# Split-precision matmul pass order, later waits on the low halves, and a spare PSUM region for the last groups' side products

A Trainium2 kernel in raw Bass, reviewed for correctness before it was run.

## The reference

~~~python
import numpy as np
import jax
import jax.numpy as jnp
def _softmax(x, axis=-1):
    return jax.nn.softmax(x, axis=axis)
def _gelu(x):
    return jax.nn.gelu(x, approximate=True)
def _silu(x):
    return jax.nn.silu(x)
def _sigmoid(x):
    return jax.nn.sigmoid(x)
def _layernorm(x, axis=-1, eps=1e-05):
    m = jnp.mean(x, axis=axis, keepdims=True)
    v = jnp.var(x, axis=axis, keepdims=True)
    return (x - m) / jnp.sqrt(v + eps)
def _scatter_add(tgt, idx, src, axis=0):
    return tgt.at[idx].add(src)
def _segment_sum(src, seg, n):
    return jax.ops.segment_sum(src, seg, n)
kernel_name = 'mk_adj_ffn_d1_adj_r2_c61a5a'
def setup_inputs(seed: int=0):
    np.random.seed(seed)
    _w = jnp.asarray
    def _rec_inputs():
        import jax
        import jax.numpy as jnp
        _gk = jax.random.key(seed)
        x = -0.0002928 + 1 * jax.random.normal(jax.random.fold_in(_gk, 1), (8, 1024, 128), jnp.float32)
        _a = jax.random.bernoulli(jax.random.fold_in(_gk, 2), 0.00195312, (8, 1024, 1024))
        _a = jnp.logical_or(_a, jnp.swapaxes(_a, -1, -2))
        _a = jnp.logical_or(_a, jnp.eye(1024, dtype=bool))
        adj = _a.astype(jnp.int32)
        return (x, adj)
    x, adj = _rec_inputs()
    def _L0_gnn_setup():
        import jax, jax.numpy as jnp
        import numpy as np
        NEG_INF = -1000000000.0
        LEAKY_SLOPE = 0.2
        key = jax.random.key(seed)
        k1, k2, k3, k4 = jax.random.split(key, 4)
        B, N, D_in, D_out = (8, 1024, 128, 128)
        x = jax.random.normal(k1, (B, N, D_in), dtype=jnp.float32)
        adj_matrix = jax.random.randint(k2, (B, N, N), 0, 2, dtype=jnp.int32)
        W = jax.random.normal(k3, (D_out, D_in), dtype=jnp.float32) / np.sqrt(D_in)
        a = jax.random.normal(k4, (1, 2 * D_out), dtype=jnp.float32) / np.sqrt(2 * D_out)
        return {'x': x, 'adj_matrix': adj_matrix, 'W': W, 'a': a}
    _L0_gnn_all = _L0_gnn_setup()
    _L0_gnn_in = {k: v for k, v in _L0_gnn_all.items() if k in ('W', 'a')}
    del _L0_gnn_all
    def _L0_ffn_setup():
        import jax, jax.numpy as jnp
        import numpy as np
        BN_EPS = 0.001
        def _bn(h, g, b, m, v):
            return g * (h - m) * jax.lax.rsqrt(v + BN_EPS) + b
        key = jax.random.key(seed)
        ks = jax.random.split(key, 8)
        B, F, Df = (128, 64, 128)
        E, H, D = (8, 128, 128)
        s1 = 1.0 / np.sqrt(Df)
        s2 = 1.0 / np.sqrt(H)
        return {'x': jax.random.normal(ks[0], (B, F, Df), jnp.float32), 'Wr': jax.random.normal(ks[1], (Df, E), jnp.float32) * s1, 'br': jnp.zeros((E,), jnp.float32), 'W1': jax.random.normal(ks[2], (E, Df, H), jnp.float32) * s1, 'b1': jnp.zeros((E, H), jnp.float32), 'g1': jnp.ones((E, H), jnp.float32), 'be1': jnp.zeros((E, H), jnp.float32), 'm1': jnp.zeros((E, H), jnp.float32), 'v1': jnp.ones((E, H), jnp.float32), 'W2': jax.random.normal(ks[3], (E, H, H), jnp.float32) * s2, 'b2': jnp.zeros((E, H), jnp.float32), 'g2': jnp.ones((E, H), jnp.float32), 'be2': jnp.zeros((E, H), jnp.float32), 'm2': jnp.zeros((E, H), jnp.float32), 'v2': jnp.ones((E, H), jnp.float32), 'Wo': jax.random.normal(ks[4], (E, H, D), jnp.float32) * s2, 'bo': jnp.zeros((E, D), jnp.float32)}
    _L0_ffn_all = _L0_ffn_setup()
    _L0_ffn_in = {k: v for k, v in _L0_ffn_all.items() if k in ('Wr', 'br', 'W1', 'b1', 'g1', 'be1', 'm1', 'v1', 'W2', 'b2', 'g2', 'be2', 'm2', 'v2', 'Wo', 'bo')}
    del _L0_ffn_all
    return {'x': x, 'adj': adj, 'L0_gnn_W': _L0_gnn_in['W'], 'L0_gnn_a': _L0_gnn_in['a'], 'L0_ffn_Wr': _L0_ffn_in['Wr'], 'L0_ffn_br': _L0_ffn_in['br'], 'L0_ffn_W1': _L0_ffn_in['W1'], 'L0_ffn_b1': _L0_ffn_in['b1'], 'L0_ffn_g1': _L0_ffn_in['g1'], 'L0_ffn_be1': _L0_ffn_in['be1'], 'L0_ffn_m1': _L0_ffn_in['m1'], 'L0_ffn_v1': _L0_ffn_in['v1'], 'L0_ffn_W2': _L0_ffn_in['W2'], 'L0_ffn_b2': _L0_ffn_in['b2'], 'L0_ffn_g2': _L0_ffn_in['g2'], 'L0_ffn_be2': _L0_ffn_in['be2'], 'L0_ffn_m2': _L0_ffn_in['m2'], 'L0_ffn_v2': _L0_ffn_in['v2'], 'L0_ffn_Wo': _L0_ffn_in['Wo'], 'L0_ffn_bo': _L0_ffn_in['bo']}
def reference(x, adj, L0_gnn_W, L0_gnn_a, L0_ffn_Wr, L0_ffn_br, L0_ffn_W1, L0_ffn_b1, L0_ffn_g1, L0_ffn_be1, L0_ffn_m1, L0_ffn_v1, L0_ffn_W2, L0_ffn_b2, L0_ffn_g2, L0_ffn_be2, L0_ffn_m2, L0_ffn_v2, L0_ffn_Wo, L0_ffn_bo):
    import jax
    import jax.numpy as jnp
    def _L0_gnn_ref(x, adj_matrix, W, a):
        import jax, jax.numpy as jnp
        import numpy as np
        NEG_INF = -1000000000.0
        LEAKY_SLOPE = 0.2
        h = jnp.einsum('bnd,od->bno', x, W)
        D = h.shape[-1]
        a_left, a_right = (a[0, :D], a[0, D:])
        e = (h @ a_left)[:, :, None] + (h @ a_right)[:, None, :]
        e = jnp.where(e > 0, e, LEAKY_SLOPE * e)
        e = jnp.where(adj_matrix == 0, NEG_INF, e)
        alpha = jax.nn.softmax(e, axis=-1)
        return jnp.einsum('bij,bjd->bid', alpha, h)
    def _L0_ffn_ref(x, Wr, br, W1, b1, g1, be1, m1, v1, W2, b2, g2, be2, m2, v2, Wo, bo):
        import jax, jax.numpy as jnp
        import numpy as np
        BN_EPS = 0.001
        def _bn(h, g, b, m, v):
            return g * (h - m) * jax.lax.rsqrt(v + BN_EPS) + b
        feat = jnp.mean(x, axis=0)
        w = jax.nn.softmax(feat @ Wr + br, axis=-1)
        h = jnp.einsum('bfd,edh->bfeh', x, W1) + b1
        h = jax.nn.relu(_bn(h, g1, be1, m1, v1))
        h = jnp.einsum('bfeh,ehk->bfek', h, W2) + b2
        h = jax.nn.relu(_bn(h, g2, be2, m2, v2))
        y = jnp.einsum('bfeh,ehd->bfed', h, Wo) + bo
        return jnp.einsum('bfed,fe->bfd', y, w)
    x = x + _L0_gnn_ref(_layernorm(x, axis=-1), adj, L0_gnn_W, L0_gnn_a)
    x = x + _L0_ffn_ref(_layernorm(x, axis=-1), L0_ffn_Wr, L0_ffn_br, L0_ffn_W1, L0_ffn_b1, L0_ffn_g1, L0_ffn_be1, L0_ffn_m1, L0_ffn_v1, L0_ffn_W2, L0_ffn_b2, L0_ffn_g2, L0_ffn_be2, L0_ffn_m2, L0_ffn_v2, L0_ffn_Wo, L0_ffn_bo)
    return x
_drawn_inputs = setup_inputs
def setup_inputs(seed=0):
    import zlib
    import numpy as np
    out = dict(_drawn_inputs(seed))
    spreads = {'L0_ffn_br': (0.0, 0.302),
     'L0_ffn_b1': (0.0, 0.461),
     'L0_ffn_g1': (1.0, 0.2),
     'L0_ffn_be1': (0.0, 0.474),
     'L0_ffn_m1': (0.0, 0.454),
     'L0_ffn_v1': (1.0, 0.6),
     'L0_ffn_b2': (0.0, 0.333),
     'L0_ffn_g2': (1.0, 0.2),
     'L0_ffn_be2': (0.0, 0.353),
     'L0_ffn_m2': (0.0, 0.342),
     'L0_ffn_v2': (1.0, 0.6),
     'L0_ffn_bo': (0.0, 0.1)}
    factors = {}
    for name, (base, spread) in spreads.items():
        noise = np.random.default_rng([zlib.crc32(name.encode()), seed]).standard_normal(out[name].shape)
        drawn = base * np.exp(spread * noise) if base else spread * noise
        out[name] = jnp.asarray(drawn.astype(out[name].dtype))
    for name, factor in factors.items():
        out[name] = (out[name] * factor).astype(out[name].dtype)
    return out
~~~

## The kernel before

This version passed the check below.

Parts that the change does not touch are left out, as marked.

~~~python
from contextlib import ExitStack
import concourse.bass as bass
from concourse import mybir
P = 128
F32 = mybir.dt.float32
F32R = mybir.dt.float32r
BF16 = mybir.dt.bfloat16
I32 = mybir.dt.int32
ALU = mybir.AluOpType
ACT = mybir.ActivationFunctionType
AX_X = mybir.AxisListType.X
LN_EPS = 1e-5
BN_EPS = 1e-3
SLOPE = 0.2
MASKED = 1e30
DVE_SHARE, ACT_SHARE, POOL_SHARE = range(0, 4), range(4, 6), range(6, 8)
LAG = 3
def gat_moe(nc, x, adj, gnn_W, gnn_a, Wr, br, W1, b1, g1, be1, m1, v1, W2, b2, g2, be2, m2, v2, Wo, bo, out):
    B, N, D = x.shape
    E, _, H = W1.shape
    U = N // P
    NT = N // P
    assert B == 8 and U == 8 and E == 8 and D == P and H == P
    TOK = B * P
    HALF = TOK // 2
# ... lines 26 to 28 left out
    with ctx:
        def sb(name, shape, dt=F32):
            return ctx.enter_context(nc.sbuf_tensor(name, shape, dt))
        def sem(name):
            return ctx.enter_context(nc.semaphore(name))
# ... lines 34 to 107 left out
        bank = ctx.enter_context(nc.psum_tensor("bank", [P, 8, 512], F32))
# ... lines 109 to 176 left out
        lg_psum = sem("lg_psum")
        lg_ready = sem("lg_ready")
        lmax_ready = sem("lmax_ready")
        loff_ready = sem("loff_ready")
# ... lines 181 to 184 left out
        rb_ready = sem("rb_ready")
        rT_psum = sem("rT_psum")
        rT_ready = sem("rT_ready")
        yc2_psum = sem("yc2_psum")
        yc2_ready = sem("yc2_ready")
        y_ready = sem("y_ready")
        yT_psum = sem("yT_psum")
        out_ready = sem("out_ready")
        z1_ready = sem("z1_ready")
        a1_ready = sem("a1_ready")
        hi1_ready = sem("hi1_ready")
        lo1_ready = sem("lo1_ready")
        z2_ready = sem("z2_ready")
        a2_ready = sem("a2_ready")
        hi2_ready = sem("hi2_ready")
        lo2_ready = sem("lo2_ready")
        z3_done = sem("z3_done")
        def runs(first, last, v):
            return not isinstance(v, int) or first <= v <= last
        def turn(u, s, lag):
            return (u - 1, s - lag) if s >= lag else (u - 2, s - lag + E)
        def early(u, s):
            return isinstance(u, int) and u == 1 and s < LAG
        def score_of(u, s):
            return a2 if early(u, s) and s % 2 == 0 else score[:]
        def await_turns(eng, semaphore, value):
            if not isinstance(value, int) or value > 0:
                eng.wait_ge(semaphore, value)
        def over_groups(eng, body, last):
            body(1)
            with eng.Fori(2, U) as u:
                body(u)
            for u in range(U, last + 1):
                body(u)
        block = ctx.enter_context(nc.Block())
        @block.sync
        def _(sp):
            def load_tile(u, s, wait):
                n = 8 * u + s
                if wait:
                    sp.wait_ge(mask_ready, n - 1)
                sp.dma_start(adj_t[:, s % 2, :], adj[s, bass.ds(u * P, P), :]).then_inc(adj_loaded[s % 2], 16)
                if not isinstance(n, int) or n >= 4:
                    sp.wait_ge(x1_ready, n - 3)
                sp.dma_start(x_t[:, s % 4, :], x[s, bass.ds(u * P, P), :]).then_inc(xt_loaded[s % 4], 16)
            def load_batch(b):
                if b >= 2:
# ... lines 232 to 236 left out
            sp.dma_start(W_sb[:], gnn_W).then_inc(gnn_loaded, 16)
            sp.dma_start(a_cols[:], gnn_a.rearrange("o (c p) -> p (o c)", c=2), allow_slow_non_contiguous=True).then_inc(gnn_loaded, 16)
            load_batch(1)
            for s in range(2):
# ... lines 241 to 246 left out
            sp.dma_start(Wo_raw, Wo.rearrange("e h d -> h e d")).then_inc(w_loaded, 16)
            sp.dma_start(Wr_sb[:], Wr).then_inc(w_loaded, 16)
            sp.dma_start(br_b[:], br.partition_broadcast(P)).then_inc(w_loaded, 16)
            sp.dma_start(bo_sb[:], bo).then_inc(w_loaded, 16)
            load_batch(2)
# ... lines 252 to 255 left out
            def store(g):
                sp.wait_ge(out_ready, g + 1)
                slot = x1[:, bass.ds((g % 3) * TOK, TOK)].rearrange("p (b d) -> p b d", b=B)
                sp.dma_start(out_groups[g] if isinstance(g, int) else
                             out_groups[bass.ds(g, 1)].rearrange("t p b d -> (t p) b d"), slot).then_inc(stored, 16)
            for s in range(8):
                load_tile(1, s, True)
# ... lines 263 to 270 left out
        def _(pool):
            nc.gpsimd.memset(ident[:], 0.0).then_inc(consts, 1)
            nc.gpsimd.memset(big[:], MASKED).then_inc(consts, 1)
            nc.gpsimd.memset(minus_half[:], -0.5).then_inc(consts, 1)
# ... lines 275 to 280 left out
            def score_table(b):
                pool.wait_ge(prc, b + 1)
                nc.gpsimd.tensor_scalar(neg_r02[:, b], neg_r[:, b], SLOPE, 1.0, ALU.mult, ALU.mult).then_inc(pr02, 1)
            def batch_rstd(b):
                pool.wait_ge(pve, b + 1)
# ... lines 286 to 300 left out
            pool.wait_ge(prm_ready, 1)
            nc.gpsimd.tensor_scalar(bn_t[:], pair[0], BN_EPS, None, ALU.add).then_inc(bn_step, 1)
            pool.wait_ge(bn_step, 1)
            tt(bn_s[:], bn_t[:], minus_half[:], ALU.pow).then_inc(bn_step, 1)
            for b in range(3, B):
                score_table(b - 2)
                batch_rstd(b)
                if b == 3:
                    pool.wait_ge(bn_step, 2)
                    tt(bn_s[:], bn_s[:], pair[1], ALU.mult).then_inc(bn_step, 1)
                    tt(bn_t[:], pair[2], pair[3], ALU.subtract).then_inc(bn_step, 1)
                    pool.wait_ge(bn_step, 4)
                    tt(bn_t[:], bn_t[:], bn_s[:], ALU.mult).then_inc(bn_step, 1)
                    pool.wait_ge(bn_step, 5)
                    tt(bn_t[:], bn_t[:], pair[4], ALU.add).then_inc(bn_step, 1)
                    pool.wait_ge(bn_step, 6)
                    nc.gpsimd.tensor_scalar(neg_t2[:], bn_t[:, E:2 * E], -1.0, None, ALU.mult).then_inc(bn_step, 1)
                    nc.gpsimd.tensor_copy(t2_diag[:, 0:E * E:E + 1], bn_t[:, E:2 * E]).then_inc(bn_step, 1)
                if b == 5:
                    pool.wait_ge(Wo_hi_ready, 1)
                    tt(Wo_lo[:], Wo_raw.rearrange("p e d -> p (e d)"), Wo_hi[:].bitcast(F32), ALU.subtract).then_inc(Wo_lo_ready, 1)
            score_table(B - 2)
            score_table(B - 1)
            def group_rstd(g):
                pool.wait_ge(var_ready, g + 1)
                await_turns(pool, xn_ready, g)
                nc.gpsimd.tensor_tensor(rstd[:], var_eps[:], minus_half[:, 0:B], ALU.pow).then_inc(rstd_ready, 1)
            def group_sum(g):
                pool.wait_ge(xn_ready, g + 1)
                await_turns(pool, meanT_psum, g)
                tt(node_sum[:], xn_y[:, 0:TOK // 2], xn_y[:, TOK // 2:TOK], ALU.add).then_inc(sum_step, 1)
                pool.wait_ge(sum_step, 3 * g + 1)
                tt(node_sum[:, 0:TOK // 4], node_sum[:, 0:TOK // 4], node_sum[:, TOK // 4:TOK // 2], ALU.add).then_inc(sum_step, 1)
                pool.wait_ge(sum_step, 3 * g + 2)
                tt(node_sum[:, 0:P], node_sum[:, 0:P], node_sum[:, P:2 * P], ALU.add).then_inc(sum_step, 1)
            def iteration(u):
                for s in range(8):
                    if isinstance(u, int) and u == 1 and s == 0:
                        pool.wait_ge(s2_ready, 1)
                        tt(W2_raw, W2_raw, s2_b, ALU.mult).then_inc(W2_scaled, 1)
                        pool.wait_ge(W1_hi_ready, 1)
                        tt(W1_lo[:], W1_raw, W1_hi[:].bitcast(F32), ALU.subtract).then_inc(W1_lo_ready, 1)
                        pool.wait_ge(W2_hi_ready, 1)
                        tt(W2_lo[:], W2_raw, W2_hi[:].bitcast(F32), ALU.subtract).then_inc(W2_lo_ready, 1)
                    if s == 1 and runs(0, U - 1, u - 1):
                        group_rstd(u - 1)
# ... lines 347 to 349 left out
                    if runs(0, U - 1, ge) and not (isinstance(u, int) and u >= U):
                        pool.wait_ge(hi2_ready, E * ge + e + 1)
                        tt(a2_lo[:], a2, a2_hi[:].bitcast(F32), ALU.subtract).then_inc(lo2_ready, 1)
            over_groups(pool, iteration, U + 1)
        @block.scalar
        def _(act):
            def relu1(u, s):
# ... lines 357 to 359 left out
                k = E * g + e
                act.wait_ge(z1_ready, k + 1)
                await_turns(act, lo1_ready, k)
                nc.scalar.activation(a1, za, ACT.Relu, bias=bn_t[:, e:e + 1], scale=bn_s[:, e:e + 1]).then_inc(a1_ready, 1)
            def hi1(u, s):
                g, e = turn(u, s, LAG)
# ... lines 366 to 368 left out
                act.wait_ge(a1_ready, k + 1)
                await_turns(act, z2_ready, k)
                nc.scalar.activation(a1_hi[:], a1, ACT.Copy).then_inc(hi1_ready, 1)
            def hi2(u, s):
                g, e = turn(u, s, LAG + 1)
# ... lines 374 to 376 left out
                act.wait_ge(a2_ready, k + 1)
                await_turns(act, z3_done, k)
                nc.scalar.activation(a2_hi[:], a2, ACT.Copy).then_inc(hi2_ready, 1)
            def copy_pT(u, s, half):
                b = (s - 1) % 8
# ... lines 382 to 385 left out
                if half == 0:
                    await_turns(act, o_ready, m)
                nc.scalar.activation(probsT[:, 4 * half:4 * half + 4].rearrange("p t i -> p (t i)"), ptb, ACT.Copy).then_inc(pt_copied, 1)
            def add_edges(u, s):
                if not runs(0, U - 1, u):
                    return
                n = 8 * u + s
                act.wait_ge(adj_loaded[s % 2], 16 * (4 * u + s // 2 + 1))
                await_turns(act, score_ready, n - 1)
                nc.scalar.activation(mask[:, s % 2], adj_t[:, s % 2, :], ACT.Relu, bias=big[:, 0:1], scale=-MASKED).then_inc(mask_ready, 1)
            def exponentials(u, s):
                if not runs(0, U - 1, u):
                    return
                n = 8 * u + s
                act.wait_ge(score_ready, n + 1)
                await_turns(act, pt_psum, 2 * n)
                nc.scalar.activation(probs[:], score_of(u, s), ACT.Exp, bias=row_min[:, s % 2:s % 2 + 1], scale=-1.0,
                                     accum_out=row_sum[:, s % 2:s % 2 + 1]).then_inc(p_ready, 1)
            def step(u, s):
                    n = 8 * u + s
                    g = u - 1
                    if s == LAG + 1 and runs(0, U - 1, g):
                        act.wait_ge(rb_psum, g + 1)
                        await_turns(act, a2_ready, 8 * g)
                        nc.scalar.activation(route_b[:].rearrange("p e f -> p (e f)"), zb, ACT.Copy).then_inc(rb_ready, 1)
                    copy_pT(u, s, 0)
                    add_edges(u, s)
                    if early(u, s):
                        copy_pT(u, s, 1)
                    relu1(u, s)
                    if s == LAG and runs(0, U - 1, g):
                        act.wait_ge(meanT_psum, g + 1)
                        nc.scalar.activation(meanT[:], ob[:, 0:P], ACT.Copy).then_inc(meanT_ready, 1)
                    if not early(u, s):
                        copy_pT(u, s, 1)
                    hi1(u, s)
                    if s == LAG - 1 and runs(0, U - 1, g):
                        act.wait_ge(xT_psum, g + 1)
                        nc.scalar.activation(xT_hi[:], za, ACT.Copy).then_inc(xhi_ready, 1)
                    if s == LAG and runs(0, U - 1, g):
                        act.wait_ge(loff_ready, g + 1)
                        nc.scalar.activation(route_e[:], logit_off[:], ACT.Exp, accum_out=route_sum[:]).then_inc(re_ready, 1)
                    exponentials(u, s)
                    hi2(u, s)
            def batch_normalise(b):
                act.wait_ge(psh, b + 1)
                if b >= 1:
                    act.wait_ge(pT, 2 * b)
                for t in ACT_SHARE:
                    last = nc.scalar.activation(pro_xn[:, t * D:(t + 1) * D], pro_x[:, b % 2, t * D:(t + 1) * D], ACT.Identity,
                                                bias=pro_shift[:, t:t + 1], scale=pro_rstd[:, t:t + 1])
                last.then_inc(pxn, 1)
            batch_normalise(0)
            for b in range(B + 1):
                for i in range(2 if b < B else 0):
                    act.wait_ge(pT, 2 * b + i + 1)
                    if b >= 1 and i == 0:
                        act.wait_ge(ph, b)
                    half = slice(i * HALF, (i + 1) * HALF)
                    nc.scalar.activation(pro_xnT[:, half], za[:, half], ACT.Copy).then_inc(pTc, 1)
                if b == B:
                    act.wait_ge(s2_psum, 1)
                    nc.scalar.activation(s2_b, za, ACT.Copy).then_inc(s2_ready, 1)
                if b >= 1:
                    copy_pT(0, b - 1, 0)
# ... lines 451 to 457 left out
                if b < B:
                    act.wait_ge(pl, 2 * b + 2)
                    if b == B - 1:
                        act.wait_ge(Wo_lo_ready, 1)
                    nc.scalar.activation(h_all[:, b], pro_h[:, :, 0:D], ACT.Copy).then_inc(phc, 1)
                if b == 5:
                    act.wait_ge(yc_psum, 1)
                    nc.scalar.activation(y_const[:], bank[0:E, 0, 0:D], ACT.Copy).then_inc(yc_ready, 1)
                if b < B:
                    act.wait_ge(pr, b + 1)
                    nc.scalar.activation(neg_r[:, b], za, ACT.Copy).then_inc(prc, 1)
                if b >= 1:
                    exponentials(0, b - 1)
                if b == 0:
                    act.wait_ge(prm_psum, 1)
                    nc.scalar.activation(prm[:], bank[:, 6, 0:10 * E], ACT.Copy).then_inc(prm_ready, 1)
                    act.wait_ge(w_loaded, 16 * 6)
                    nc.scalar.activation(Wo_hi[:], Wo_raw.rearrange("p e d -> p (e d)"), ACT.Copy).then_inc(Wo_hi_ready, 1)
                if b == 1:
                    nc.scalar.activation(W1_hi[:], W1_raw, ACT.Copy).then_inc(W1_hi_ready, 1)
            def iteration(u):
                for s in range(8):
                    if u is not None and not (isinstance(u, int) and u > U and s > 5):
                        step(u, s)
                    if isinstance(u, int) and u == 1 and s == 0:
                        act.wait_ge(W2_scaled, 1)
                        nc.scalar.activation(W2_hi[:], W2_raw, ACT.Copy).then_inc(W2_hi_ready, 1)
            over_groups(act, iteration, U + 1)
        @block.vector
        def _(dve):
            v = nc.vector
            dve.wait_ge(WT_psum, 1)
            v.tensor_copy(W_aug[:, 0:D], bank[:, 6, 0:D]).then_inc(WT_ready, 1)
            dve.wait_ge(wl_psum, 1)
            v.tensor_copy(W_aug[:, D:D + 2], bank[:, 0, 0:2]).then_inc(wl_ready, 1)
            def batch(b):
                return pro_x[:, b % 2, :].rearrange("p (t d) -> p t d", d=D)
            def batch_stats(b):
# ... lines 496 to 505 left out
                dve.wait_ge(pag, b + 1)
                v.tensor_scalar(pro_var[:, b % 2], pro_mv[:, b % 2, :, 1], LN_EPS, None, ALU.add).then_inc(pve, 1)
            def batch_shift(b):
                dve.wait_ge(prs, b + 1)
                if b >= 1:
                    dve.wait_ge(pxn, 3 * b)
                v.scalar_tensor_tensor(pro_shift[:], pro_mv[:, b % 2, :, 0], -1.0, pro_rstd[:], ALU.mult, ALU.mult).then_inc(psh, 1)
            def batch_normalise(b):
                if b >= 1:
# ... lines 515 to 519 left out
            def batch_scores(b):
                dve.wait_ge(ph, b + 1)
                v.tensor_scalar(neg_r_col[:], pro_h[:, :, D + 1], -1.0, None, ALU.mult).then_inc(pl, 1)
                v.tensor_scalar(neg_l08[:, b * U:(b + 1) * U], pro_h[:, :, D], -(1.0 - SLOPE), None, ALU.mult).then_inc(pl, 1)
            def x1_tile(um, b):
                return x1[:, bass.ds((um % 3) * TOK + b * D, D)]
            def gate2(u, s):
# ... lines 527 to 529 left out
                k = E * ge + e
                dve.wait_ge(z2_ready, k + 1)
                await_turns(dve, lo2_ready, k)
                if e == 0:
                    dve.wait_ge(rb_ready, ge + 1)
                v.scalar_tensor_tensor(a2.rearrange("p (b f) -> p b f", b=B),
                                       zb.rearrange("p (b f) -> p b f", b=B), neg_t2[:, e:e + 1],
                                       route_b[:, e:e + 1, :].to_broadcast([P, B, P]),
                                       ALU.max, ALU.mult).then_inc(a2_ready, 1)
            def scores(u, s):
                await_turns(dve, p_ready, 8 * u + s - early(u, s))
                v.scalar_tensor_tensor(score_of(u, s), neg_r[:, s], neg_l08[:, bass.ds(s * U + u, 1)], neg_r02[:, s],
                                       ALU.add, ALU.min).then_inc(e_ready, 1)
            def step(u, s, columns=None):
                    g = u - 1
# ... lines 545 to 552 left out
                    if old:
# ... lines 554 to 558 left out
                        v.scalar_tensor_tensor(x1_tile(um, b2_), ob[:, 0:D], row_rcp[:, c:c + 1], x_t[:, b2_ % 4, :],
                                               ALU.mult, ALU.add).then_inc(x1_ready, 1)
                    if old:
                        dve.wait_ge(x1_ready, m2_ + 1)
                        await_turns(dve, mv_ready, m2_)
                        if b2_ == 0:
                            await_turns(dve, xn_ready, um)
                    if live and not early(u, s):
                        scores(u, s)
                    if columns:
# ... lines 569 to 574 left out
                    if live:
                        dve.wait_ge(e_ready, n + 1)
                        dve.wait_ge(mask_ready, n + 1)
                    m = n - 1
                    if runs(0, 8 * U - 1, m):
                        dve.wait_ge(p_ready, m + 1)
                        v.reciprocal(row_rcp[:, 1 - c:2 - c], row_sum[:, 1 - c:2 - c]).then_inc(rcp_ready, 1)
                    if old:
                        v.bn_aggr(mean_var[:, b2_, :], stats[:]).then_inc(mv_ready, 1)
                    if live:
                        v.tensor_tensor_reduce(score_of(u, s), score_of(u, s), mask[:, c], 1.0, 3e38, ALU.add, ALU.min,
                                               row_min[:, c:c + 1]).then_inc(score_ready, 1)
                    if s == 1 and runs(0, U - 1, g):
                        dve.wait_ge(mv_ready, 8 * g + 8)
                        v.tensor_scalar(var_eps[:], mean_var[:, :, 1], LN_EPS, None, ALU.add).then_inc(var_ready, 1)
                    if s == LAG and runs(0, U - 1, g):
                        dve.wait_ge(lg_psum, g + 1)
                        await_turns(dve, loff_ready, g)
                        v.scalar_tensor_tensor(logits[:], za[:, 0:E], 1.0 / B, br_b[:], ALU.mult, ALU.add).then_inc(lg_ready, 1)
                    if s == LAG and runs(0, U - 1, g):
                        dve.wait_ge(lg_ready, g + 1)
                        v.reduce_max(logit_max[:], logits[:], AX_X).then_inc(lmax_ready, 1)
                        dve.wait_ge(lmax_ready, g + 1)
                        v.tensor_scalar(logit_off[:], logits[:], logit_max[:], None, ALU.subtract).then_inc(loff_ready, 1)
                    gate2(u, s)
                    if s == LAG and runs(0, U - 1, g):
                        dve.wait_ge(re_ready, g + 1)
                        await_turns(dve, route_ready, g)
                        v.reciprocal(route_rcp[:], route_sum[:]).then_inc(rr_ready, 1)
                        dve.wait_ge(rr_ready, g + 1)
                        v.tensor_scalar(route[:], route_e[:], route_rcp[:], None, ALU.mult).then_inc(route_ready, 1)
                    ge, e = turn(u, s, LAG)
                    if runs(0, U - 1, ge):
                        k = E * ge + e
                        dve.wait_ge(hi1_ready, k + 1)
                        v.tensor_tensor(a1_lo[:], a1, a1_hi[:].bitcast(F32), ALU.subtract).then_inc(lo1_ready, 1)
                    if s == LAG - 1 and runs(0, U - 1, g):
                        dve.wait_ge(xhi_ready, g + 1)
                        v.tensor_tensor(xT_lo[:], za, xT_hi[:].bitcast(F32), ALU.subtract).then_inc(xlo_ready, 1)
                    if s == LAG + 2 and runs(0, U - 1, u - 2):
                        dve.wait_ge(yT_psum, u - 1)
                        slot = x1[:, bass.ds(((u - 2) % 3) * TOK, TOK)]
                        v.tensor_tensor(slot, slot, za, ALU.add).then_inc(out_ready, 1)
                    if s == LAG + 3 and runs(0, U - 1, g):
                        dve.wait_ge(rT_psum, g + 1)
                        v.tensor_copy(routeT[:], za[0:E, 0:P]).then_inc(rT_ready, 1)
                    if s == LAG + 4 and runs(0, U - 1, g):
                        dve.wait_ge(yc2_psum, g + 1)
                        await_turns(dve, y_ready, g)
                        v.tensor_copy(yc_T[:], za[:, 0:P]).then_inc(yc2_ready, 1)
                    if s == LAG + 1 and runs(0, U - 1, u - 2):
                        dve.wait_ge(z3_done, 8 * (u - 1))
                        dve.wait_ge(yc2_ready, u - 1)
                        v.tensor_tensor(xn_y[:].rearrange("p (b f) -> p b f", b=B), yb.rearrange("p (b f) -> p b f", b=B),
                                        yc_T[:].unsqueeze(1).to_broadcast([P, B, P]), ALU.add).then_inc(y_ready, 1)
                    if s == LAG - 2 and runs(0, U - 1, g):
                        dve.wait_ge(rstd_ready, g + 1)
                        for b in range(B):
                            last = v.tensor_scalar(xn_y[:, b * D:(b + 1) * D], x1_tile(g, b), mean_var[:, b, 0:1],
                                                   rstd[:, b:b + 1], ALU.subtract, ALU.mult)
                        last.then_inc(xn_ready, 1)
                    ge, e = turn(u, s, LAG + 1)
                    if isinstance(u, int) and u >= U and runs(0, U - 1, ge):
                        dve.wait_ge(hi2_ready, E * ge + e + 1)
                        v.tensor_tensor(a2_lo[:], a2, a2_hi[:].bitcast(F32), ALU.subtract).then_inc(lo2_ready, 1)
            batch_stats(0)
            batch_shift(0)
            batch_normalise(0)
            for b in range(B + 1):
                if b + 1 < B:
                    batch_stats(b + 1)
                if b >= 1:
                    dve.wait_ge(pr02, b)
                    step(0, b - 1, batch_scores if b < B else None)
                else:
                    batch_shift(1)
                    batch_scores(0)
                if b + 1 < B:
                    batch_normalise(b + 1)
            dve.wait_ge(pxn, 3 * B)
            def iteration(u):
                for s in range(8):
                    if not (isinstance(u, int) and u > U and s > 5):
                        step(u, s)
            over_groups(dve, iteration, U + 1)
        @block.tensor
        def _(pe):
            mm = nc.tensor.matmul
            pe.wait_ge(ident_ready, 1)
            pe.wait_ge(gnn_loaded, 32)
            nc.tensor.transpose(bank[:, 6, 0:D], W_sb[:], ident[:]).then_inc(WT_psum, 1)
            mm(bank[:, 0, 0:2], W_sb[:], a_cols[:], start=True, stop=True).then_inc(wl_psum, 1)
            def three(z, w_hi, w_lo, a_hi, a_lo, clear=True, close=True):
                for w, a, first, final in ((w_hi, a_hi, clear, False), (w_hi, a_lo, False, False), (w_lo, a_hi, False, close)):
                    for i in range(2):
                        last = mm(z[:, i * HALF:(i + 1) * HALF], w, a[:, i * HALF:(i + 1) * HALF], start=first, stop=final)
                return last
            def transpose_group(src, done):
                for b in range(B):
                    last = nc.tensor.transpose(za[:, b * P:(b + 1) * P], src[:, b * P:(b + 1) * P], ident[:])
                last.then_inc(done, 1)
            def layer1(u, s):
                g, e = turn(u, s, LAG)
                if not runs(0, U - 1, g):
                    return None
                k = E * g + e
                if e == 0:
                    pe.wait_ge(xlo_ready, g + 1)
                if s == LAG + 1 and runs(0, U - 1, u - 1):
                    pe.wait_ge(lg_ready, u)
                if s == LAG + 3 and runs(0, U - 1, u - 2):
                    pe.wait_ge(out_ready, u - 1)
                if s == LAG + 4 and runs(0, U - 1, u - 1):
                    pe.wait_ge(rT_ready, u)
                if s == 0 and runs(0, U - 1, u - 2):
                    pe.wait_ge(yc2_ready, u - 1)
                await_turns(pe, a1_ready, k)
                w = slice(e * H, (e + 1) * H)
                three(za, W1_hi[:, w], W1_lo[:, w], xT_hi[:], xT_lo[:]).then_inc(z1_ready, 1)
                return k
            def transpose_probs(u, s, half):
                m = 8 * u + s - 1
                if not runs(0, 8 * U - 1, m):
                    return
                if half == 0:
                    pe.wait_ge(p_ready, m + 1)
                await_turns(pe, pt_copied, 2 * m + half)
                for t in range(4):
                    q = 4 * half + t
                    last = nc.tensor.transpose(ptb[:, t * P:(t + 1) * P], probs[:, q * P:(q + 1) * P], ident[:])
                last.then_inc(pt_psum, 1)
            def layer3(u, s):
                g, e = turn(u, s, LAG + 2)
                if not runs(0, U - 1, g):
                    return
                k = E * g + e
                pe.wait_ge(lo2_ready, k + 1)
                if e == 0:
                    await_turns(pe, y_ready, g)
                w = slice(e * D, (e + 1) * D)
                three(yb, Wo_hi[:, w], Wo_lo[:, w], a2_hi[:], a2_lo[:], e == 0, e == E - 1).then_inc(z3_done, 1)
            def layer2(u, s):
                g, e = turn(u, s, LAG + 1)
                if not runs(0, U - 1, g):
                    return
                k = E * g + e
                pe.wait_ge(lo1_ready, k + 1)
                await_turns(pe, a2_ready, k)
                if e == 0:
                    pe.wait_ge(rb_ready, g + 1)
                w = slice(e * H, (e + 1) * H)
                three(zb, W2_hi[:, w], W2_lo[:, w], a1_hi[:], a1_lo[:]).then_inc(z2_ready, 1)
            def attend(u, s, halves=(0, 1)):
                m = 8 * u + s - 1
                b = (s - 1) % 8
                if not runs(0, 8 * U - 1, m):
                    return
                g = u - 1
                for i in halves:
                    if i == 0:
                        await_turns(pe, x1_ready, m)
                        if s == LAG and runs(0, U - 1, g):
                            pe.wait_ge(meanT_ready, g + 1)
                    pe.wait_ge(pt_copied, 2 * m + i + 1)
                    for t in range(4 * i, 4 * i + 4):
                        last = mm(ob[:, 0:D], probsT[:, t, :], h_all[:, b, t, :], start=(t == 0), stop=(t == NT - 1))
                    if i == 1:
                        last.then_inc(o_ready, 1)
            def step(u, s):
                    g = u - 1
                    mine = runs(0, U - 1, g)
                    transpose_probs(u, s, 0)
                    k1 = layer1(u, s)
                    if s == LAG and mine:
                        pe.wait_ge(sum_step, 3 * g + 3)
                        await_turns(pe, x1_ready, 8 * u + s - 1 if runs(0, 8 * U, 8 * u + s - 1) else 8 * U)
                        nc.tensor.transpose(ob[:, 0:P], node_sum[:, 0:P], ident[:]).then_inc(meanT_psum, 1)
                    layer2(u, s)
                    transpose_probs(u, s, 1)
                    if s >= LAG - 1 and s != LAG + 1 and k1 is not None:
                        pe.wait_ge(a1_ready, k1 + 1)
                    if s == LAG - 1 and mine:
                        pe.wait_ge(xn_ready, g + 1)
                        transpose_group(xn_y, xT_psum)
                    if s == LAG and mine:
                        pe.wait_ge(meanT_ready, g + 1)
                        mm(za[:, 0:E], meanT[:], Wr_sb[:], start=True, stop=True).then_inc(lg_psum, 1)
                    if s == LAG + 2 and runs(0, U - 1, u - 2):
                        pe.wait_ge(y_ready, u - 1)
                        transpose_group(xn_y, yT_psum)
                    if s == LAG + 3 and mine:
                        mm(za[0:E, 0:P], route[:], ident[:], start=True, stop=True).then_inc(rT_psum, 1)
                    if s == LAG + 4 and mine:
                        pe.wait_ge(rT_ready, g + 1)
                        mm(za[:, 0:P], y_const[:], routeT[:], start=True, stop=True).then_inc(yc2_psum, 1)
                    layer3(u, s)
                    attend(u, s)
                    if s == LAG and mine:
                        pe.wait_ge(route_ready, g + 1)
                        await_turns(pe, a2_ready, 8 * g)
                        for e in range(E):
                            last = nc.tensor.transpose(zb[:, e * P:(e + 1) * P], route[:, e:e + 1].to_broadcast([P, P]), ident[:])
                        last.then_inc(rb_psum, 1)
            for b in range(B + 1):
                if b < B:
                    pe.wait_ge(pxn, 3 * b + 3)
                    if b == 0:
                        pe.wait_ge(WT_ready, 1)
                        pe.wait_ge(wl_ready, 1)
                    else:
                        pe.wait_ge(prc, b)
                    for t in range(NT):
                        last = nc.tensor.transpose(za[:, t * P:(t + 1) * P], pro_xn[:, t * D:(t + 1) * D], ident[:])
                        if t % 4 == 3:
                            last.then_inc(pT, 1)
                else:
                    pe.wait_ge(bn_step, 8)
                    pe.wait_ge(prc, B)
                    for e in range(E):
                        last = nc.tensor.transpose(za[:, e * P:(e + 1) * P], bn_s[:, E + e:E + e + 1].to_broadcast([P, P]), ident[:])
                    last.then_inc(s2_psum, 1)
                if b >= 1:
# ... lines 797 to 809 left out
                if b == 5:
                    pe.wait_ge(bn_step, 8)
                    pe.wait_ge(w_loaded, 16 * 6)
                    for e in range(E):
                        mm(bank[0:E, 0, 0:D], t2_diag[:, e * E:(e + 1) * E], Wo_raw[:, e, :], start=(e == 0), stop=False)
                    mm(bank[0:E, 0, 0:D], ident[0:E, 0:E], bo_sb[:], start=False, stop=True).then_inc(yc_psum, 1)
                if b >= 1:
                    attend(0, b - 1, (0,))
# ... lines 818 to 826 left out
                if b == 0:
                    pe.wait_ge(prm_loaded, 16 * 10)
                    nc.tensor.transpose(bank[:, 6, 0:P], prm_rows[:], ident[:]).then_inc(prm_psum, 1)
            def iteration(u):
                for s in range(8):
# ... lines 832 to 841 left out
_INS = ["x", "adj", "L0_gnn_W", "L0_gnn_a", "L0_ffn_Wr", "L0_ffn_br", "L0_ffn_W1", "L0_ffn_b1", "L0_ffn_g1",
        "L0_ffn_be1", "L0_ffn_m1", "L0_ffn_v1", "L0_ffn_W2", "L0_ffn_b2", "L0_ffn_g2", "L0_ffn_be2", "L0_ffn_m2",
        "L0_ffn_v2", "L0_ffn_Wo", "L0_ffn_bo"]
def kernel(**inputs):
# ... lines 846 to 850 left out
    for name in _INS:
        a = np.ascontiguousarray(inputs[name])
        arrays["in_" + name] = a
        args.append(nc.dram_tensor("in_" + name, a.shape, mybir.dt.from_np(a.dtype), kind="ExternalInput").ap())
    out = nc.dram_tensor("out_0", arrays["in_x"].shape, F32, kind="ExternalOutput").ap()
# ... lines 856 to 859 left out
~~~

## The change

The change shortens the dependency chain around the three-pass matmuls. `three` now runs both passes that need only the high half of the activations first, and waits for the low half only before the last pass, so the matmul overlaps the subtraction that makes the low half. Once attention has finished, the transposes, router logits and constant term move from `za` to banks 6 and 7, so layer 1 no longer takes turns with them in the last groups. The Vector engine also makes `xT_lo` and the output sum before the next `a1_lo`.

~~~diff
--- before.py
+++ after.py
@@ -204,8 +204,12 @@
         def turn(u, s, lag):
             return (u - 1, s - lag) if s >= lag else (u - 2, s - lag + E)
         def early(u, s):
             return isinstance(u, int) and u == 1 and s < LAG
+        def ending(u, s):
+            return isinstance(u, int) and (u > U or (u == U and s >= LAG - 1))
+        def side(u, s):
+            return bank[:, 6:8, :].rearrange("p a n -> p (a n)") if ending(u, s) else za
         def score_of(u, s):
             return a2 if early(u, s) and s % 2 == 0 else score[:]
         def await_turns(eng, semaphore, value):
             if not isinstance(value, int) or value > 0:
@@ -420,9 +424,9 @@
                         copy_pT(u, s, 1)
                     hi1(u, s)
                     if s == LAG - 1 and runs(0, U - 1, g):
                         act.wait_ge(xT_psum, g + 1)
-                        nc.scalar.activation(xT_hi[:], za, ACT.Copy).then_inc(xhi_ready, 1)
+                        nc.scalar.activation(xT_hi[:], side(u, s), ACT.Copy).then_inc(xhi_ready, 1)
                     if s == LAG and runs(0, U - 1, g):
                         act.wait_ge(loff_ready, g + 1)
                         nc.scalar.activation(route_e[:], logit_off[:], ACT.Exp, accum_out=route_sum[:]).then_inc(re_ready, 1)
                     exponentials(u, s)
@@ -589,9 +593,9 @@
                         v.tensor_scalar(var_eps[:], mean_var[:, :, 1], LN_EPS, None, ALU.add).then_inc(var_ready, 1)
                     if s == LAG and runs(0, U - 1, g):
                         dve.wait_ge(lg_psum, g + 1)
                         await_turns(dve, loff_ready, g)
-                        v.scalar_tensor_tensor(logits[:], za[:, 0:E], 1.0 / B, br_b[:], ALU.mult, ALU.add).then_inc(lg_ready, 1)
+                        v.scalar_tensor_tensor(logits[:], side(u, s)[:, 0:E], 1.0 / B, br_b[:], ALU.mult, ALU.add).then_inc(lg_ready, 1)
                     if s == LAG and runs(0, U - 1, g):
                         dve.wait_ge(lg_ready, g + 1)
                         v.reduce_max(logit_max[:], logits[:], AX_X).then_inc(lmax_ready, 1)
                         dve.wait_ge(lmax_ready, g + 1)
@@ -602,27 +606,27 @@
                         await_turns(dve, route_ready, g)
                         v.reciprocal(route_rcp[:], route_sum[:]).then_inc(rr_ready, 1)
                         dve.wait_ge(rr_ready, g + 1)
                         v.tensor_scalar(route[:], route_e[:], route_rcp[:], None, ALU.mult).then_inc(route_ready, 1)
+                    if s == LAG - 1 and runs(0, U - 1, g):
+                        dve.wait_ge(xhi_ready, g + 1)
+                        v.tensor_tensor(xT_lo[:], side(u, s), xT_hi[:].bitcast(F32), ALU.subtract).then_inc(xlo_ready, 1)
+                    if s == LAG + 2 and runs(0, U - 1, u - 2):
+                        dve.wait_ge(yT_psum, u - 1)
+                        slot = x1[:, bass.ds(((u - 2) % 3) * TOK, TOK)]
+                        v.tensor_tensor(slot, slot, side(u, s), ALU.add).then_inc(out_ready, 1)
                     ge, e = turn(u, s, LAG)
                     if runs(0, U - 1, ge):
                         k = E * ge + e
                         dve.wait_ge(hi1_ready, k + 1)
                         v.tensor_tensor(a1_lo[:], a1, a1_hi[:].bitcast(F32), ALU.subtract).then_inc(lo1_ready, 1)
-                    if s == LAG - 1 and runs(0, U - 1, g):
-                        dve.wait_ge(xhi_ready, g + 1)
-                        v.tensor_tensor(xT_lo[:], za, xT_hi[:].bitcast(F32), ALU.subtract).then_inc(xlo_ready, 1)
-                    if s == LAG + 2 and runs(0, U - 1, u - 2):
-                        dve.wait_ge(yT_psum, u - 1)
-                        slot = x1[:, bass.ds(((u - 2) % 3) * TOK, TOK)]
-                        v.tensor_tensor(slot, slot, za, ALU.add).then_inc(out_ready, 1)
                     if s == LAG + 3 and runs(0, U - 1, g):
                         dve.wait_ge(rT_psum, g + 1)
-                        v.tensor_copy(routeT[:], za[0:E, 0:P]).then_inc(rT_ready, 1)
+                        v.tensor_copy(routeT[:], side(u, s)[0:E, 0:P]).then_inc(rT_ready, 1)
                     if s == LAG + 4 and runs(0, U - 1, g):
                         dve.wait_ge(yc2_psum, g + 1)
                         await_turns(dve, y_ready, g)
-                        v.tensor_copy(yc_T[:], za[:, 0:P]).then_inc(yc2_ready, 1)
+                        v.tensor_copy(yc_T[:], side(u, s)[:, 0:P]).then_inc(yc2_ready, 1)
                     if s == LAG + 1 and runs(0, U - 1, u - 2):
                         dve.wait_ge(z3_done, 8 * (u - 1))
                         dve.wait_ge(yc2_ready, u - 1)
                         v.tensor_tensor(xn_y[:].rearrange("p (b f) -> p b f", b=B), yb.rearrange("p (b f) -> p b f", b=B),
@@ -663,35 +667,42 @@
             pe.wait_ge(ident_ready, 1)
             pe.wait_ge(gnn_loaded, 32)
             nc.tensor.transpose(bank[:, 6, 0:D], W_sb[:], ident[:]).then_inc(WT_psum, 1)
             mm(bank[:, 0, 0:2], W_sb[:], a_cols[:], start=True, stop=True).then_inc(wl_psum, 1)
-            def three(z, w_hi, w_lo, a_hi, a_lo, clear=True, close=True):
-                for w, a, first, final in ((w_hi, a_hi, clear, False), (w_hi, a_lo, False, False), (w_lo, a_hi, False, close)):
+            def three(z, w_hi, w_lo, a_hi, a_lo, await_lo, clear=True, close=True):
+                for w, a, first, final in ((w_hi, a_hi, clear, False), (w_lo, a_hi, False, False), (w_hi, a_lo, False, close)):
+                    if a is a_lo:
+                        await_lo()
                     for i in range(2):
                         last = mm(z[:, i * HALF:(i + 1) * HALF], w, a[:, i * HALF:(i + 1) * HALF], start=first, stop=final)
                 return last
-            def transpose_group(src, done):
+            def transpose_group(z, src, done):
                 for b in range(B):
-                    last = nc.tensor.transpose(za[:, b * P:(b + 1) * P], src[:, b * P:(b + 1) * P], ident[:])
+                    last = nc.tensor.transpose(z[:, b * P:(b + 1) * P], src[:, b * P:(b + 1) * P], ident[:])
                 last.then_inc(done, 1)
             def layer1(u, s):
                 g, e = turn(u, s, LAG)
                 if not runs(0, U - 1, g):
                     return None
                 k = E * g + e
                 if e == 0:
-                    pe.wait_ge(xlo_ready, g + 1)
-                if s == LAG + 1 and runs(0, U - 1, u - 1):
+                    pe.wait_ge(xhi_ready, g + 1)
+                if ending(u, s):
+                    pass
+                elif s == LAG + 1 and runs(0, U - 1, u - 1):
                     pe.wait_ge(lg_ready, u)
-                if s == LAG + 3 and runs(0, U - 1, u - 2):
+                elif s == LAG + 3 and runs(0, U - 1, u - 2):
                     pe.wait_ge(out_ready, u - 1)
-                if s == LAG + 4 and runs(0, U - 1, u - 1):
+                elif s == LAG + 4 and runs(0, U - 1, u - 1):
                     pe.wait_ge(rT_ready, u)
-                if s == 0 and runs(0, U - 1, u - 2):
+                elif s == 0 and runs(0, U - 1, u - 2):
                     pe.wait_ge(yc2_ready, u - 1)
                 await_turns(pe, a1_ready, k)
                 w = slice(e * H, (e + 1) * H)
-                three(za, W1_hi[:, w], W1_lo[:, w], xT_hi[:], xT_lo[:]).then_inc(z1_ready, 1)
+                def await_lo():
+                    if e == 0:
+                        pe.wait_ge(xlo_ready, g + 1)
+                three(za, W1_hi[:, w], W1_lo[:, w], xT_hi, xT_lo, await_lo).then_inc(z1_ready, 1)
                 return k
             def transpose_probs(u, s, half):
                 m = 8 * u + s - 1
                 if not runs(0, 8 * U - 1, m):
@@ -707,24 +718,25 @@
                 g, e = turn(u, s, LAG + 2)
                 if not runs(0, U - 1, g):
                     return
                 k = E * g + e
-                pe.wait_ge(lo2_ready, k + 1)
+                pe.wait_ge(hi2_ready, k + 1)
                 if e == 0:
                     await_turns(pe, y_ready, g)
                 w = slice(e * D, (e + 1) * D)
-                three(yb, Wo_hi[:, w], Wo_lo[:, w], a2_hi[:], a2_lo[:], e == 0, e == E - 1).then_inc(z3_done, 1)
+                three(yb, Wo_hi[:, w], Wo_lo[:, w], a2_hi, a2_lo, lambda: pe.wait_ge(lo2_ready, k + 1),
+                      e == 0, e == E - 1).then_inc(z3_done, 1)
             def layer2(u, s):
                 g, e = turn(u, s, LAG + 1)
                 if not runs(0, U - 1, g):
                     return
                 k = E * g + e
-                pe.wait_ge(lo1_ready, k + 1)
+                pe.wait_ge(hi1_ready, k + 1)
                 await_turns(pe, a2_ready, k)
                 if e == 0:
                     pe.wait_ge(rb_ready, g + 1)
                 w = slice(e * H, (e + 1) * H)
-                three(zb, W2_hi[:, w], W2_lo[:, w], a1_hi[:], a1_lo[:]).then_inc(z2_ready, 1)
+                three(zb, W2_hi[:, w], W2_lo[:, w], a1_hi, a1_lo, lambda: pe.wait_ge(lo1_ready, k + 1)).then_inc(z2_ready, 1)
             def attend(u, s, halves=(0, 1)):
                 m = 8 * u + s - 1
                 b = (s - 1) % 8
                 if not runs(0, 8 * U - 1, m):
@@ -750,24 +762,30 @@
                         await_turns(pe, x1_ready, 8 * u + s - 1 if runs(0, 8 * U, 8 * u + s - 1) else 8 * U)
                         nc.tensor.transpose(ob[:, 0:P], node_sum[:, 0:P], ident[:]).then_inc(meanT_psum, 1)
                     layer2(u, s)
                     transpose_probs(u, s, 1)
-                    if s >= LAG - 1 and s != LAG + 1 and k1 is not None:
+                    z = side(u, s)
+                    if s >= LAG - 1 and s != LAG + 1 and k1 is not None and not ending(u, s):
                         pe.wait_ge(a1_ready, k1 + 1)
                     if s == LAG - 1 and mine:
                         pe.wait_ge(xn_ready, g + 1)
-                        transpose_group(xn_y, xT_psum)
+                        transpose_group(z, xn_y, xT_psum)
                     if s == LAG and mine:
                         pe.wait_ge(meanT_ready, g + 1)
-                        mm(za[:, 0:E], meanT[:], Wr_sb[:], start=True, stop=True).then_inc(lg_psum, 1)
+                        mm(z[:, 0:E], meanT[:], Wr_sb[:], start=True, stop=True).then_inc(lg_psum, 1)
                     if s == LAG + 2 and runs(0, U - 1, u - 2):
                         pe.wait_ge(y_ready, u - 1)
-                        transpose_group(xn_y, yT_psum)
+                        if ending(u, s):
+                            pe.wait_ge(lg_ready, min(u, U))
+                            await_turns(pe, yc2_ready, u - 1)
+                        transpose_group(z, xn_y, yT_psum)
                     if s == LAG + 3 and mine:
-                        mm(za[0:E, 0:P], route[:], ident[:], start=True, stop=True).then_inc(rT_psum, 1)
+                        if ending(u, s):
+                            pe.wait_ge(out_ready, u - 1)
+                        mm(z[0:E, 0:P], route[:], ident[:], start=True, stop=True).then_inc(rT_psum, 1)
                     if s == LAG + 4 and mine:
                         pe.wait_ge(rT_ready, g + 1)
-                        mm(za[:, 0:P], y_const[:], routeT[:], start=True, stop=True).then_inc(yc2_psum, 1)
+                        mm(z[:, 0:P], y_const[:], routeT[:], start=True, stop=True).then_inc(yc2_psum, 1)
                     layer3(u, s)
                     attend(u, s)
                     if s == LAG and mine:
                         pe.wait_ge(route_ready, g + 1)
~~~

## The check

The check is the build for the chip, then a run in the instruction-level simulator with its race detector on. The run must end, and the outputs must be finite and agree with the reference within bounds. The ways it can end:

A. it passes
B. a data race: two accesses to the same memory (SBUF, PSUM or DRAM) that nothing orders, a PSUM bank conflict among them
C. a semaphore race: a wait that different increments can meet, or an increment or clear that is not ordered with a wait and can change what the wait sees
D. deadlock or hang: instructions wait on each other for ever, whether the build finds the cycle, the simulator stops, or the run times out
E. NaN or inf turns up in an output or on the way
F. wrong values: finite, but they differ from the reference by more than the check allows
G. a read of memory that was never written or still holds another tile's data, or an access out of bounds
H. the build refuses the kernel: no space, an operand or instruction that the hardware rules do not allow, or a check of the builder such as low-precision accumulation
I. the chip stops the program with an error

## The review, before the run

The definitions of `za`, `zb`, `yb`, `ptb` and `ob` are not shown. Their sizes fill eight banks, and the prologue's use of bank 6 fits `ptb` and `ob` being banks 6 and 7.

**Spare region, u = 8 from s = 2, and u = 9.**
- Entry: `attend(8, 0)` waits for `pt_copied` 128, so the last `ptb` read is over. `xn_ready` 8 follows `x1_ready` 64 on the Vector engine, so the last `ob` read is over.
- `meanT` in `ob` at (8,3): `layer1(8,3)` runs earlier in that step and waits for both `xhi_ready` 8 and `xlo_ready` 8. Safe.
- Logits wait for `meanT_ready`. yT waits for `lg_ready` 8 and `yc2_ready` u-1. rT waits for `out_ready` 7, and groups 0 to 6 give exactly seven. The constant term waits for `rT_ready` 8. Safe.
- `za` at the switch: (8,0) is not yet `ending`, so `yc2_ready` 7 is still awaited. The `elif` chain is equivalent for the other trips, since its values of s are distinct.

**Pass order.** `start` stays on hi·hi and `stop` on the last pass, for each half and bank. `a is a_lo` compares two distinct objects. The sum holds the same three products.

**Layers 2 and 3.** `zb` is still guarded by `a2_ready` k and `rb_ready`, and `yb` by `y_ready`. Neither bank is the source of the low half being awaited: `a1_lo` comes from `a1`, and `a2_lo` from `a2`. Starting on the high half is safe here.

**Layer 1, u = 1 to 7.** This place deserves the least trust. Here `side(u, s)` returns `za`, so at s = 2 `transpose_group(z, xn_y, xT_psum)` puts xT into `za`. `za` then has two readers: ScalarE for `xT_hi`, then VectorE for `v.tensor_tensor(xT_lo[:], side(u, s), xT_hi[:].bitcast(F32), ALU.subtract)`, which waits for `xhi_ready` g+1.

At s = 3, e = 0, PE used to wait for `xlo_ready`, which protected both `xT_lo` and the source in `za`. It now waits for `pe.wait_ge(xhi_ready, g + 1)`, and `three(za, ...)` writes all of `za` twice before `await_lo` reaches `xlo_ready`. The same increment therefore releases the Vector read and the PE overwrite.

Other edges that might order them, between the transposes at (u,2) and `layer1(u,3)`:
- `p_ready` 8u+3 comes from `exponentials(u, 2)`. Its `score_ready` precedes `xT_lo` in the Vector step, and ScalarE waits for nothing from `xT_lo`.
- `pt_copied` 16u+4 belongs to copies issued before `xT_hi`.
- `a1_ready` 8g belongs to `relu1(u, 2)`, also before `xT_hi`.
- `x1_ready` 8u+1 comes from earlier in the Vector step.
- `hi2_ready` for `layer3(u, 2)` comes from an earlier step.
- `lo1_ready` for the `a1_lo` after `xT_lo` is first awaited by `layer2(u, 3)`, after the write.

None covers the read. Making `xT_lo` earlier on the Vector engine and waiting for `p_ready` may make the good order likely, but nothing enforces it. The Trainium skill's PSUM page says TensorE writing a bank while VectorE reads it is a collision that the hardware does not arbitrate. If the write landed first, `xT_lo` would be formed from partial layer-1 sums. The first exposed trip is u = 1, s = 3. Only u = 8 is safe, because its xT lies in banks 6 and 7.

**Deadlock.** At (u,2), `xT_psum` needs `lo1_ready` only from step (u,1), so moving `xT_lo` ahead of `a1_lo` closes no cycle. At (u,5), yT likewise needs nothing from that step's `a1_lo`.

**Build.** The new operands keep the old shapes and dtypes, and `min(u, U)` sees only integers.

A 8%, B 82%, C 1%, D 2%, E 1%, F 4%, G 1%, H 1%, I 0%
Forecast: B.

## The result

The version failed with a data race.

~~~text
PsumBankConflict: PSUM bank conflict (core 0): PE WRITE(bank) and the earlier DVE READ(bank) both use PSUM bank 0, partitions 0-31, and nothing orders them: the earlier instruction is DVE instruction #274 and engine PE is only synchronized with DVE instructions through #273. Two engines may not access one 2048-byte PSUM bank within the same 32-partition quadrant at the same time, reads included and whether or not their bytes overlap (here partitions 0-127 on DVE and 0-127 on PE): the bank is one single-ported RAM per partition and the hardware does not arbitrate. On trn2 the NEFF runs to completion and NRT reports TRAINIUM_NC_ERROR_TYPE_PSUM_COLLISION (NRT_EXEC_COMPLETED_WITH_ERR, code 1004), a colliding read can return corrupted data and a colliding Activation or DVE write is mostly dropped; measured for every pairing of a PE write, an Activation read or write and a DVE read or write in one block, clean across quadrants and across banks. Order the two with a semaphore wait, or put them on different banks. (neuron-cc's scheduler fences such pairs, in a pass concourse does not run; Tile serializes the accesses to each PSUM bank.)
Prior Instruction I-1657 : DVE TensorTensor wait:S[xhi_ready]>=1 out=[dt.float32r@xT_lo_set:[[1024, 128], [1, 1024]]] in=[dt.float32@bank_set:[[4096, 128], [1, 1024]], dt.float32@xT_hi_set:[[1024, 128], [1, 1024]]] op=AluOpType.subtract  update:S[xlo_ready]++1
Current Instruction I-2849 :  PE Matmult wait:S[xhi_ready]>=1 out=[dt.float32@bank_set:[[4096, 128], [1, 512]]] in=[dt.float32r@xT_hi_set:[[1024, 128], [1, 512]], dt.float32r@W1_hi_set:[[1024, 128], [1, 128]]] start_tensor_calc=True stop_tensor_calc=False tile_size=(128, 128) tile_position=(0, 0) 
~~~

## The repair

A later version passed the same check. Against the failing version:

~~~diff
--- before.py
+++ after.py
@@ -679,19 +679,19 @@
                 for b in range(B):
                     last = nc.tensor.transpose(z[:, b * P:(b + 1) * P], src[:, b * P:(b + 1) * P], ident[:])
                 last.then_inc(done, 1)
             def layer1(u, s):
                 g, e = turn(u, s, LAG)
                 if not runs(0, U - 1, g):
                     return None
                 k = E * g + e
                 if e == 0:
-                    pe.wait_ge(xhi_ready, g + 1)
+                    pe.wait_ge(xhi_ready if ending(u, s) else xlo_ready, g + 1)
                 if ending(u, s):
                     pass
                 elif s == LAG + 1 and runs(0, U - 1, u - 1):
                     pe.wait_ge(lg_ready, u)
                 elif s == LAG + 3 and runs(0, U - 1, u - 2):
                     pe.wait_ge(out_ready, u - 1)
                 elif s == LAG + 4 and runs(0, U - 1, u - 1):
                     pe.wait_ge(rT_ready, u)
                 elif s == 0 and runs(0, U - 1, u - 2):
~~~

## Why

**The fault.** In groups 0 to 6, `side(u, s)` is `za`, so `transpose_group(z, xn_y, xT_psum)` at s = 2 leaves the transposed tokens in `za`. Two engines read them. ScalarE makes `xT_hi` and increments `xhi_ready`. VectorE then waits for that increment and runs `v.tensor_tensor(xT_lo[:], side(u, s), xT_hi[:].bitcast(F32), ALU.subtract)`, whose completion increments `xlo_ready`.

`layer1` at s = 3, e = 0 overwrites `za`. Before the change it waited for `xlo_ready`. That one wait did two jobs: it said that `xT_lo` could be read, and that the last reader of `za` was done. The change kept only the first job. It moved `pe.wait_ge(xlo_ready, g + 1)` into `await_lo`, ahead of the third pass, and left `pe.wait_ge(xhi_ready, g + 1)` at the front. The first two passes of `three(za, ...)` therefore write all of `za` with no wait for the Vector read.

**The message.** Both instructions carry `wait:S[xhi_ready]>=1`. The awaited value is g + 1, so g = 0. The Vector instruction therefore belongs to u = 1, s = 2, and the matmul to u = 1, s = 3, e = 0.
- The Vector instruction reads 1024 columns of `bank`, which is two banks of 512, and writes `xT_lo`.
- The matmul has `start_tensor_calc=True`, reads `xT_hi` and `W1_hi`, and writes 512 columns. It is the first half of the hi·hi pass, and it shares bank 0 with the read.
- PE is "only synchronized with DVE instructions through #273", and the read is #274. In u = 1, s = 2, the last visible Vector operation before `xT_lo` is the `tensor_tensor_reduce`. PE is ordered behind that one through `score_ready` and `p_ready`. This fits #273, but the numbering is not shown.
- At k = 0, `await_turns(pe, a1_ready, k)` emits no wait, so it adds no order on this trip.

**The repair.** One line changes: `pe.wait_ge(xhi_ready if ending(u, s) else xlo_ready, g + 1)`. For u = 1 to 7, PE again waits for the completion of the Vector read before its first write to `za`. The ScalarE read is covered too, because `xT_lo` itself waited for `xhi_ready`. This is a real ordering edge, so it cures the fault and does not merely silence the check.

For u = 8, s = 3, `ending` is true. There the tokens lie in banks 6 and 7, `za` is not the source of `xT_lo`, and `xhi_ready` is enough. The wait inside `await_lo` still protects the third pass on that trip. For u = 1 to 7 it is now redundant and harmless.

**Not part of the fault.** The repair keeps the new pass order, the late `lo1_ready` and `lo2_ready` waits of layers 2 and 3, the spare region, its extra waits and the earlier place of `xT_lo` in the Vector stream. The later version passed with all of these. The earlier Vector place gives no order to PE. On the reported trip it changes nothing, because at u = 1, s = 2 no `a1_lo` is made; on later trips it may shorten the window.

**Not settled.** The message shows a missing order. It does not show that the two accesses overlapped in time, nor that any value was wrong. Conflicts on later trips were not reported, although the same code gives the same missing edge for u = 2 to 7 (not run separately).

## On a chip

It can do harm on a chip: the Trainium skill's PSUM page says that a TensorE write and a VectorE read of one bank and quadrant at the same time are not arbitrated, raise a collision error and can give the reader wrong data. From the code, a matmul that lands before the read also replaces the tokens from which `xT_lo` is made. Whether the two would meet in time on a given run is not shown.

## The review in hindsight

The review was right, and named the pair, the bank's owner and the first trip. The deciding step was to ask what the removed wait had protected: "PE used to wait for `xlo_ready`, which protected both `xT_lo` and the source in `za`." From there, "The same increment therefore releases the Vector read and the PE overwrite" is the tool's message, in which both instructions wait for `xhi_ready` at 1.

It then closed the other paths by listing semaphores that PE awaits between the transposes and `layer1`, and by placing each increment before or after `xT_lo` in program order. The list leaves out `lo2_ready`, which `layer3(u, 2)` awaits for u = 2 to 7. Its increment comes from the Pool engine at (u,1), whose subtraction waits for `hi2_ready`, and that follows `gate2(u, 1)`, which comes before `xT_lo` in the Vector stream, so the conclusion stands. The one that comes after, `lo1_ready`, is first awaited by `layer2(u, 3)`, behind the write. That list separates a real race from a redundant wait.

It also split the trips correctly: only u = 8 is safe, which is the split that the repair makes with `ending(u, s)`.

One small point: it lists `a1_ready` 8g and the `hi2_ready` of `layer3(u, 2)` as waits on every such trip. At u = 1 the `a1_ready` value is 0, so `await_turns` emits nothing, and `layer3(1, 2)` returns before its waits. This does not alter the conclusion.

## What to carry to other kernels

When a wait is moved later or replaced by an earlier signal, list everything it ordered: the data that the waiter reads, and also the buffer that the waiter overwrites while the signalling instruction reads it. A high/low split like this one, made straight from PSUM, reads its source twice, so the high half's semaphore does not free that bank. Check each trip separately where the buffer depends on the trip: layer 1's early start was sound here only at u = 8, whose tokens lay in other banks.
